# A change to a kernel

A Trainium2 kernel in raw Bass. Each change is traced through the code before it is run; then its result is given, and at the end why.

## The inputs

From the reference program:

~~~python
kernel_name = 'mk_seq_preln_d1_jaxref_r8_f3d498'
_drawn_inputs = setup_inputs
def setup_inputs(seed: int=0):
    np.random.seed(seed)
    _w = jnp.asarray
    def _L0_attn_setup():
        import jax, jax.numpy as jnp
        import numpy as np
        DIM_IN, DIM_K, DIM_V, N_QUERY = (128, 128, 128, 8)
        def _kaiming_uniform(key, shape):
            fan_in = shape[-2] if len(shape) > 1 else shape[-1]
            gain = 1.0 / np.sqrt(3.0)
            bound = gain * np.sqrt(3.0 / fan_in)
            return jax.random.uniform(key, shape, jnp.float32, -bound, bound)
        key = jax.random.key(seed)
        kx, kq, kk, kv, ko = jax.random.split(key, 5)
        x = jax.random.normal(kx, (4, 256, DIM_IN), dtype=jnp.float32)
        proj_q = _kaiming_uniform(kq, (N_QUERY, DIM_IN, DIM_K))
        proj_k = _kaiming_uniform(kk, (DIM_IN, DIM_K))
        proj_v = _kaiming_uniform(kv, (DIM_IN, DIM_V))
        proj_o = _kaiming_uniform(ko, (N_QUERY, DIM_IN, DIM_V))
        return {'x': x, 'proj_q': proj_q, 'proj_k': proj_k, 'proj_v': proj_v, 'proj_o': proj_o}
    _L0_attn_in = _L0_attn_setup()
    def _L0_ffn_setup():
        import jax, jax.numpy as jnp
        import numpy as np
        EMBED = 128
        D_FF = 4 * EMBED
        N_EXPERTS = 8
        TOP_K = 2
        B, S = (2, 128)
        key = jax.random.key(seed)
        ks = jax.random.split(key, 10)
        sc_d = 1.0 / np.sqrt(EMBED)
        sc_h = 1.0 / np.sqrt(D_FF)
        return {'inputs': jax.random.normal(ks[0], (B, S, EMBED), jnp.float32), 'rw1': jax.random.normal(ks[1], (EMBED, D_FF), jnp.float32) * sc_d, 'rb1': jnp.zeros((D_FF,), jnp.float32), 'rw2': jax.random.normal(ks[2], (D_FF, N_EXPERTS), jnp.float32) * sc_h, 'rb2': jnp.zeros((N_EXPERTS,), jnp.float32), 'W1': jax.random.normal(ks[3], (N_EXPERTS, EMBED, D_FF), jnp.float32) * sc_d, 'b1': jnp.zeros((N_EXPERTS, D_FF), jnp.float32), 'W2': jax.random.normal(ks[4], (N_EXPERTS, D_FF, EMBED), jnp.float32) * sc_h, 'b2': jnp.zeros((N_EXPERTS, EMBED), jnp.float32)}
    _L0_ffn_in = _L0_ffn_setup()
    _d = {'L0_attn_x': _L0_attn_in['x'], 'L0_attn_proj_q': _L0_attn_in['proj_q'], 'L0_attn_proj_k': _L0_attn_in['proj_k'], 'L0_attn_proj_v': _L0_attn_in['proj_v'], 'L0_attn_proj_o': _L0_attn_in['proj_o'], 'L0_ffn_rw1': _L0_ffn_in['rw1'], 'L0_ffn_rb1': _L0_ffn_in['rb1'], 'L0_ffn_rw2': _L0_ffn_in['rw2'], 'L0_ffn_rb2': _L0_ffn_in['rb2'], 'L0_ffn_W1': _L0_ffn_in['W1'], 'L0_ffn_b1': _L0_ffn_in['b1'], 'L0_ffn_W2': _L0_ffn_in['W2'], 'L0_ffn_b2': _L0_ffn_in['b2']}
    _x0 = _d['L0_attn_x']
    _d['L0_attn_x'] = jax.random.normal(jax.random.fold_in(jax.random.key(seed), 1), (2, 2048, 128), dtype=_x0.dtype)
    del _x0
    return _d
def setup_inputs(seed=0):
    import zlib
    import numpy as np
    out = dict(_drawn_inputs(seed))
    spreads = {'L0_ffn_rb1': (0.0, 0.1),
     'L0_ffn_rb2': (0.0, 0.1),
     'L0_ffn_b1': (0.0, 0.1),
     'L0_ffn_b2': (0.0, 0.1)}
    factors = {}
    for name, (base, spread) in spreads.items():
        noise = np.random.default_rng([zlib.crc32(name.encode()), seed]).standard_normal(out[name].shape)
        drawn = base * np.exp(spread * noise) if base else spread * noise
        out[name] = jnp.asarray(drawn.astype(out[name].dtype))
    for name, factor in factors.items():
        out[name] = (out[name] * factor).astype(out[name].dtype)
    return out
~~~

## The kernel

This version passes the check below. Parts that the changes do not touch are left out, as marked.

~~~python
import numpy as np
B, N, D = 2, 2048, 128
HEADS = 8
P = 128
EPS = 1e-5
FF = 512
EXPERTS = 8
CH = 512
TPC = CH // P
TPB = N // P
CPB = N // CH
GPB = CPB * HEADS
TILES = B * TPB
CHUNKS = B * CPB
FT = FF // P
HI, LO = 0, 1
GR = 64
def attention(nc, t):
# ... lines 19 to 23 left out
    ds = bass.ds
    x_sb, ident = t["x_sb"], t["ident"]
    SP = 96
    YW = D + 2
    AHEAD = 3
    PV_LAG = 3
    AT_COPY, AT_O, AT_Y, AT_G, AT_MAX = 4, 3, 6, 10, 14
    PREP = 5
# ... lines 32 to 37 stand in the diff
            return ctx.enter_context(nc.sbuf_tensor(name, shape, dt))
        def pb(name, shape):
            return ctx.enter_context(nc.psum_tensor(name, shape, f32))
# ... lines 41 to 46 stand in the diff
        a_hl = sb("a_hl", [P, HEADS, 2, D], f32r)
        a_cur = sb("a_cur", [P, 2, 2, D], f32r)
        m_hl = sb("m_hl", [P, 2, HEADS, YW], f32r)
        bn = sb("bn", [P, TPB, 6])
        mv = sb("mv", [P, TPB, 2])
        mhalf = sb("mhalf", [P, TPB])
        rstd = sb("rstd", [P, TPB])
        xn = sb("xn", [P, TPB, D])
        val_hl = sb("val_hl", [P, B, 2, TPB, D], f32r)
        key_hl = sb("key_hl", [P, B, 2, N], f32r)
        spare = val_hl[:, B - 1, :, :, :].rearrange("p a (i h) d -> p (a i) h d", h=HEADS)
        lhs_hl, woT_hl = spare[:, 0:2, :, :], spare[:, 2:4, :, :]
        new_hi = sb("new_hi", [P, 2, CH], f32r)
        new_lo = sb("new_lo", [P, CH], f32r)
        q_hl = sb("q_hl", [P, 2, 2, CH], f32r)
# ... lines 62 to 69 stand in the diff
        st = pb("st", [P, 2, CH])
        mp = pb("mp", [P, 2, CH])
        ob = pb("ob", [P, 2, CH])
        wb = pb("wb", [P, 2, CH])
        s_x, s_w = sem("x_loaded"), sem("w_loaded")
        s_b2c, s_ffn = sem("b2_cleared"), sem("ffn_loaded")
        s_id0, s_id = sem("ident_cleared"), sem("ident_ready")
        s_mh, s_pad, s_pick = sem("mhalf_ready"), sem("pad_cleared"), sem("m_pick_ready")
# ... lines 78 to 84 stand in the diff
        s_xt, s_xhi, s_xlo = sem("xn_transposed"), sem("xT_hi"), sem("xT_lo")
        s_ac = sem("a_copied")
        s_q, s_nhi, s_nlo = sem("queries_done"), sem("new_hi_ready"), sem("new_lo_ready")
        s_chi, s_clo = sem("q_hi_copied"), sem("q_lo_copied")
        s_mp, s_mx, s_nm = sem("max_scores"), sem("tile_max"), sem("row_max")
        s_mt, s_row = sem("max_transposed"), sem("shift_in_q")
        s_st, s_hi, s_lo = sem("scores_done"), sem("exp_hi"), sem("exp_lo")
# ... lines 92 to 98 stand in the diff
            for b in range(B):
                if b > 0:
                    sp.wait_ge(s_x, 16 * b)
                sp.dma_start(x_sb[:, b * TPB:(b + 1) * TPB, :],
                             t["x"][b, :, :].rearrange("(n p) d -> p n d", p=P)).then_inc(s_x, 16)
            sp.dma_start(t["rw1_raw"][:, :], t["rw1"]).then_inc(s_ffn, 16)
            sp.dma_start(t["rw2_sb"][:, :, :], t["rw2"].rearrange("(f p) e -> p f e", p=P)).then_inc(s_ffn, 16)
            sp.dma_start(t["bias_raw"][0:EXPERTS * FT, :],
# ... lines 107 to 118 left out
        def _(pool):
            pool.memset(ident[:, :], 0.0).then_inc(s_id0, 1)
# ... lines 121 to 123 left out
            pool.affine_select(out=ident[:, :], in_=ident[:, :], compare_op=ALU.not_equal, fill=1.0,
                               base=0, pattern=[[-1, P]], channel_multiplier=1).then_inc(s_id, 1)
            pool.memset(pad[:, :, :], 0.0).then_inc(s_pad, 1)
            pool.memset(m_hl[:, :, :, D:YW].bitcast(f32), 0.0).then_inc(s_pick, 1)
            pool.wait_ge(s_mh, 1)
            def copy_a(head, parity):
                pool.tensor_copy(a_cur[:, parity, :, :].rearrange("p a n -> p (a n)"),
                                 a_hl[:, ds(head, 1), :, :].bitcast(f32)
                                 .rearrange("p h a n -> p (h a n)")).then_inc(s_ac, 1)
            def phase(G, head, parity):
                pool.wait_ge(s_q, G + 1)
                pool.sem_inc(s_pass, 1)
                copy_a(head, parity)
            def power(b):
# ... lines 138 to 147 stand in the diff
                        power(b + 1)
                    if b + 1 == B:
                        stop = min(stop, GPB - 2)
                    with pool.Fori(0, (stop - start) // 2) as i:
                        phase(b * GPB + start + i * 2, (i * 2 + start + 2) & (HEADS - 1), 0)
                        phase(b * GPB + start + i * 2 + 1, (i * 2 + start + 3) & (HEADS - 1), 1)
            pool.wait_ge(s_q, B * GPB)
        @block.scalar
        def _(act):
# ... lines 157 to 180 stand in the diff
                act.activation(new_hi[:, k % 2, :], wb[:, 0, :], ACT.Copy).then_inc(s_nhi, 1)
            def copy_q_hi(G, k):
                act.wait_ge(s_nhi, G + 1)
                act.activation(q_hl[:, k % 2, HI, :], new_hi[:, k % 2, :].bitcast(f32),
                               ACT.Copy).then_inc(s_chi, 1)
            def shift_row(G, k):
                act.wait_ge(s_mt, G + 1)
                act.activation(q_hl[SP:SP + 1, k % 2, HI, :], wb[SP:SP + 1, 1, :],
                               ACT.Copy).then_inc(s_row, 1)
            def exps(G, tile, fresh=False):
# ... lines 191 to 193 left out
                act.activation(pf[:, tile % 4, :], st[:, tile % 2, :], ACT.Exp)
                act.activation(pt_hl[:, tile % 4, HI, :], st[:, tile % 2, :], ACT.Exp).then_inc(s_hi, 1)
            def o_hi(G, p):
                act.wait_ge(s_pv, (G + 1) * TPB)
                act.activation(oT_hl[:, HI, :], ob[:, p, :], ACT.Copy).then_inc(s_ohi, 1)
            def phase(G, p, first=False, following=True, queries=True, prep=0, togo=0):
                q = 1 - p
                for s in range(TPB):
                    exps(G, s, fresh=first and s < 4)
                    if s == AT_O and not first:
                        o_hi(G - 1, q)
                    if s == AT_COPY and following:
                        copy_q_hi(G + 1, q)
                    if s == AT_G and queries:
# ... lines 208 to 221 stand in the diff
            shift_row(0, 0)
            for b in range(B):
                phase(b * GPB, 0, first=b == 0)
                with act.Fori(0, (GPB - 1 - PREP) // 2) as i:
                    phase(b * GPB + i * 2 + 1, 1)
                    phase(b * GPB + i * 2 + 2, 0)
                for togo in range(PREP, 0, -1):
                    phase((b + 1) * GPB - togo, togo % 2, following=togo > 1 or b + 1 < B,
                          queries=togo > 2 or b + 1 < B, prep=(b + 1) % B, togo=togo)
            o_hi(B * GPB - 1, 1)
        @block.vector
        def _(dve):
            def low(out, x, hi):
# ... lines 235 to 258 stand in the diff
            def copy_q_lo(G, k):
                dve.wait_ge(s_nlo, G + 1)
                dve.tensor_copy(q_hl[:, k % 2, LO, :], new_lo[:, :].bitcast(f32)).then_inc(s_clo, 1)
            def tile_max(G, k, n):
                dve.wait_ge(s_mp, G * TPB + n + 1)
                dve.tensor_reduce(mx[:, k, n // CPB, n % CPB:n % CPB + 1], mp[:, n % 2, :], AX.X,
                                  ALU.max).then_inc(s_mx, 1)
            def row_max(G, k):
                dve.wait_ge(s_mx, (G + 1) * TPB)
                dve.tensor_reduce(pad[:, :, SP], mx[:, k, :, :], AX.X, ALU.max,
                                  negate=True).then_inc(s_nm, 1)
            def exp_lo(G, tile):
                dve.wait_ge(s_hi, G * TPB + tile + 1)
                low(pt_hl[:, tile % 4, LO, :], pf[:, tile % 4, :], pt_hl[:, tile % 4, HI, :])\
                    .then_inc(s_lo, 1)
            def o_lo(G, p):
                dve.wait_ge(s_ohi, G + 1)
                low(oT_hl[:, LO, :], ob[:, p, :], oT_hl[:, HI, :]).then_inc(s_olo, 1)
            def y_add(G, tile0):
                dve.wait_ge(s_y, G + 1)
                units = wb[:, :, 0:2 * YW].rearrange("p c (u w) -> p c u w", w=YW)
                dve.reciprocal(rcp[:, :].rearrange("p (c u) -> p c u", u=2),
                               units[:, :, :, D]).then_inc(s_rcp, 1)
                dve.wait_ge(s_rcp, G + 1)
                for u in range(TPC):
                    tok = x_sb[:, ds(tile0 + u, 1), :].rearrange("p a d -> p (a d)")
                    last = dve.scalar_tensor_tensor(tok, units[:, u // 2, u % 2, 0:D],
                                                    rcp[:, u:u + 1], tok, ALU.mult, ALU.add)
                last.then_inc(s_yadd, 1)
            def stats(b, n):
                last = dve.bn_stats(bn[:, n, :], x_sb[:, b * TPB + n, :])
                if n == TPB - 1:
                    last.then_inc(s_bn, 1)
            def mean_var(b, half):
                dve.wait_ge(s_bn, b + 1)
                for n in range(half * TPB // 2, (half + 1) * TPB // 2):
                    last = dve.bn_aggr(mv[:, n, :], bn[:, n, :])
                if half == 1:
                    last.then_inc(s_mv, 1)
# ... lines 298 to 300 left out
            def normalise(b, n):
                dve.wait_ge(s_rstd, b + 1)
                last = dve.tensor_scalar(xn[:, n, :], x_sb[:, b * TPB + n, :],
                                         mv[:, n, 0:1], rstd[:, n:n + 1], ALU.subtract, ALU.mult)
                if n % TPC == TPC - 1:
                    last.then_inc(s_xn, 1)
            def set_one(b, c):
                dve.wait_ge(s_xn, b * CPB + c + 1)
                dve.memset(xn[:, c * TPC:(c + 1) * TPC, SP:SP + 1], 1.0).then_inc(s_one, 1)
            def val_lo(b, c):
                dve.wait_ge(s_vhi, b * CPB + c + 1)
                low(val_hl[:, b, LO, c * TPC:(c + 1) * TPC, :], xn[:, c * TPC:(c + 1) * TPC, :],
# ... lines 313 to 319 stand in the diff
                    stats(b, s)
                if togo == 4 and s < 2:
                    mean_var(b, s)
                if togo == 4 and s == 2:
                    add_eps(b)
                n = (4 - togo) * TPB + s - AT_NORM
                if 0 <= n < TPB:
                    normalise(b, n)
                if n > 0 and n % TPC == 0 and n <= TPB:
                    set_one(b, n // TPC - 1)
                for c in range(CPB):
                    if (togo, s) == AT_VLO[c]:
                        val_lo(b, c)
                    if (togo, s - 2) == AT_XT[c]:
                        key_lo(b, c)
            def phase(G, p, tile0, first=False, following=True, queries=True, prep=0, togo=0):
                q = 1 - p
                for s in range(TPB):
# ... lines 338 to 344 left out
                    elif not first:
                        exp_lo(G - 1, TPB - 1)
                    if n == TPB - 1 and following:
                        row_max(G + 1, q)
                    if s == AT_O and not first:
                        o_lo(G - 1, q)
                    if s == AT_COPY and following:
                        copy_q_lo(G + 1, q)
                    if s == AT_Y and not first:
# ... lines 354 to 359 stand in the diff
            for n in range(TPB):
                stats(0, n)
# ... lines 362 to 383 stand in the diff
                last_chunk = TPB - TPC
                phase(b * GPB, 0, T0 - TPC, first=b == 0)
                with dve.Fori(0, (GPB - 1 - PREP) // 2) as i:
                    phase(b * GPB + i * 2 + 1, 1, T0 + (i & last_chunk))
                    phase(b * GPB + i * 2 + 2, 0, T0 + (i & last_chunk))
                for togo in range(PREP, 0, -1):
                    phase((b + 1) * GPB - togo, togo % 2, T0 + last_chunk,
                          following=togo > 1 or b + 1 < B, queries=togo > 2 or b + 1 < B,
                          prep=(b + 1) % B, togo=togo)
            exp_lo(B * GPB - 1, TPB - 1)
            o_lo(B * GPB - 1, 1)
            y_add(B * GPB - 1, B * TPB - TPC)
        @block.tensor
        def _(pe):
            def product(out, lhs, rhs, start, stop):
# ... lines 399 to 427 stand in the diff
                pe.wait_ge(s_ac, G + 1)
                product(wb[:, 0, :], lambda a: a_cur[:, k % 2, a, :],
                        lambda a: key_hl[:, b, a, ds(col, CH)], True, True).then_inc(s_q, 1)
            def max_scores(b, G, k, n, fresh=False):
                if n == 0:
                    pe.wait_ge(s_nhi, G + 1)
                if not (fresh and n < 2):
                    pe.wait_ge(s_mx, G * TPB + n - 1)
                unit, c = n // CPB, n % CPB
                pe.matmul(mp[:, n % 2, :], new_hi[:, k % 2, unit * P:(unit + 1) * P],
                          key_hl[:, b, HI, c * CH:(c + 1) * CH], start=True, stop=True).then_inc(s_mp, 1)
            def max_transposes(G):
                pe.wait_ge(s_nm, G + 1)
                for u in range(TPC):
                    last = pe.transpose(wb[:, 1, u * P:(u + 1) * P], pad[:, u, :], ident[:, :])
                last.then_inc(s_mt, 1)
            def scores(b, G, p, tile, fresh=False):
# ... lines 445 to 449 left out
                product(st[:, tile % 2, :], lambda a: key_hl[:, b, a, tile * P:(tile + 1) * P],
                        lambda a: q_hl[:, p, a, :], True, True).then_inc(s_st, 1)
            def pv(b, G, p, tile):
                pe.wait_ge(s_lo, G * TPB + tile + 1)
                product(ob[:, p, :], lambda a: val_hl[:, b, a, tile, :],
                        lambda a: pt_hl[:, tile % 4, a, :],
                        tile == 0, tile == TPB - 1).then_inc(s_pv, 1)
            def project(G, head):
                pe.wait_ge(s_olo, G + 1)
                for u in range(TPC):
                    last = product(wb[:, u // 2, u % 2 * YW:(u % 2 + 1) * YW],
                                   lambda a: oT_hl[:, a, u * P:(u + 1) * P],
                                   lambda a: m_hl[:, a, ds(head, 1), :].rearrange("p h w -> p (h w)"),
                                   True, True)
                last.then_inc(s_y, 1)
            def phase(batches, G, p, head, col, first=False, following=True, queries_=True,
# ... lines 466 to 468 left out
                for s in range(TPB):
                    scores(b, G, p, s, fresh=first and s < 2)
                    n = s + AHEAD
                    if n < TPB and following:
                        max_scores(after, G + 1, q, n)
                    elif n >= TPB and queries_:
                        max_scores(after2, G + 2, p, n - TPB)
# ... lines 476 to 481 stand in the diff
                    for c in range(CPB):
                        if prep and (togo, s) == AT_XT[c]:
                            if s > AT_G:
                                pe.wait_ge(s_nlo, G + 3)
# ... lines 486 to 491 stand in the diff
                        if prep and togo in (2, 3):
# ... lines 493 to 509 stand in the diff
            queries(0, 1, 1, 0)
            for n in range(TPB):
# ... lines 512 to 519 stand in the diff
                with pe.Fori(0, (GPB - 1 - PREP) // 2) as i:
                    phase(here, b * GPB + i * 2 + 1, 1, (i * 2) & (HEADS - 1),
                          ((i + 1) & (TPB - TPC)) * P)
                    phase(here, b * GPB + i * 2 + 2, 0, (i * 2 + 1) & (HEADS - 1),
                          ((i + 2) & (TPB - TPC)) * P)
                following = (b + 1) % B
                for togo in range(PREP, 0, -1):
                    phase((b, b, following if togo == 1 else b, following if togo <= 2 else b),
                          (b + 1) * GPB - togo, togo % 2, (-togo - 1) % HEADS,
                          0 if togo <= 2 else N - CH, following=togo > 1 or b + 1 < B,
                          queries_=togo > 2 or b + 1 < B, prep=following, togo=togo)
            for tile in range(TPB - PV_LAG, TPB):
                pv(B - 1, B * GPB - 1, 1, tile)
            project(B * GPB - 1, HEADS - 1)
def experts(nc, t):
# ... lines 535 to 540 left out
    x_sb, ident = t["x_sb"], t["ident"]
# ... lines 542 to 548 left out
    with ExitStack() as ctx:
        def sb(name, shape, dt=f32):
            return ctx.enter_context(nc.sbuf_tensor(name, shape, dt))
        def pb(name, shape):
            return ctx.enter_context(nc.psum_tensor(name, shape, f32))
        def sem(name):
            return ctx.enter_context(nc.semaphore(name))
# ... lines 556 to 558 left out
        b2_hl = sb("b2_hl", [GR, 2, D], f32r)
# ... lines 560 to 568 left out
        xn = sb("xn2", [P, CH])
        xT_hl = sb("xT_hl", [P, 2, 2, CH], f32r)
        rh = sb("rh", [P, FT, CH])
        sT = sb("sT", [EXPERTS, CH])
# ... lines 573 to 585 left out
        gT = sb("gT", [GR, 2, CH], f32r)
        gbc = sb("gbc", [P, 2, CH])
        tt = sb("tt", [P, 4, CH])
        h_hl = sb("h_hl", [P, RING, 2, CH], f32r)
        y_sb = sb("y_sb", [P, CH])
        zb = pb("zb", [P, 4, CH])
        yb = pb("yb", [P, CH])
        gb = pb("gb", [P, CH])
        mb = pb("mb", [P, 2, CH])
        s_pad, s_se0, s_se1, s_sel = sem("gpad_cleared"), sem("sel_cleared"), sem("sel_half"), sem("sel_ready")
        s_iu, s_io, s_mh = sem("iota_made"), sem("iota_ready"), sem("mhalf_ready2")
        s_pass = sem("passed2")
        s_bt, s_bias = sem("bias_transposed"), sem("bias_ready")
        s_rwhi, s_rwlo = sem("rw1_hi"), sem("rw1_lo")
        s_b2hi, s_b2lo = sem("b2_hi"), sem("b2_lo")
        s_w1hi, s_w1lo, s_w2hi, s_w2lo = sem("w1_hi"), sem("w1_lo"), sem("w2_hi"), sem("w2_lo")
        s_bn, s_mv, s_ve, s_rstd, s_xn = (sem(n) for n in (
            "bn_stats2", "mean_var2", "var_eps2", "rstd_ready2", "xn_ready2"))
        s_xt, s_xhi, s_xlo = sem("x_transposed"), sem("xT_hi"), sem("xT_lo")
        s_r, s_rh, s_s, s_sT = sem("router_z"), sem("router_h"), sem("scores_done2"), sem("sT_ready")
        s_st, s_s8, s_top, s_idx, s_idf = (sem(n) for n in (
            "scores_transposed", "scores_ready", "top_ready", "idx_ready", "idxf_ready"))
        s_eq, s_mask, s_sh, s_e8, s_em, s_gs, s_gr, s_g = (sem(n) for n in (
            "equal_ready", "mask_ready", "shifted_ready", "gate_exp", "gate_masked", "gate_sum",
            "gate_rcp", "gates_ready"))
        s_gt, s_ghi, s_glo = sem("gates_transposed"), sem("gT_hi"), sem("gT_lo")
        s_gb, s_gbc = sem("gate_spread"), sem("gbc_ready")
        s_z, s_tt, s_hhi, s_hlo, s_w2 = (sem(n) for n in (
            "z_done", "tt_ready", "h_hi", "h_lo", "second_done"))
        s_y, s_ysb, s_yt, s_yadd = sem("y_chunk"), sem("y_in_sbuf"), sem("y_transposed"), sem("y_added2")
        s_out = sem("out_stored")
        block = ctx.enter_context(nc.Block())
        @block.sync
        def _(sp):
            out = t["out"].rearrange("b n d -> (b n) d")
            with sp.Fori(0, CHUNKS) as c:
                sp.wait_ge(s_yadd, c + 1)
                sp.dma_start(out[ds(c * CH, CH), :].rearrange("(u p) d -> p u d", p=P),
# ... lines 624 to 626 left out
        def _(pool):
# ... lines 628 to 633 left out
            pool.memset(gpad[:, :, :], 0.0).then_inc(s_pad, 1)
# ... lines 635 to 646 left out
            for raw, hl, hi, lo in ((w1_raw, w1_hl, s_w1hi, s_w1lo), (w2_raw, w2_hl, s_w2hi, s_w2lo)):
                for e in range(EXPERTS):
                    pool.wait_ge(hi, e + 1)
                    pool.tensor_tensor(hl[:, LO, e, :], raw[:, e, :], hl[:, HI, e, :].bitcast(f32),
                                       ALU.subtract).then_inc(lo, 1)
# ... lines 652 to 654 left out
        def _(act):
            act.activation(rw1_hl[:, HI, :], rw1_raw[:, :], ACT.Copy).then_inc(s_rwhi, 1)
            act.activation(b2_hl[:, HI, :], b2_raw[:, :], ACT.Copy).then_inc(s_b2hi, 1)
            act.wait_ge(s_bt, 1)
            act.activation(biasT[:, :], gb[:, 0:NB], ACT.Copy).then_inc(s_bias, 1)
            act.wait_ge(s_bias, 1)
            def x_hi(C, q):
                act.wait_ge(s_xt, C + 1)
                act.activation(xT_hl[:, q, HI, :], mb[:, 0, :], ACT.Copy).then_inc(s_xhi, 1)
# ... lines 664 to 667 left out
            def score(C):
                act.wait_ge(s_s, C + 1)
                act.activation(sT[:, :], mb[0:EXPERTS, 0, :], ACT.Copy).then_inc(s_sT, 1)
# ... lines 671 to 673 left out
            def gate_hi(C, q):
                act.wait_ge(s_gt, C + 1)
                act.activation(gT[:, q, :], mb[0:GR, 1, :], ACT.Copy).then_inc(s_ghi, 1)
            def gate_copy(C, e):
                act.wait_ge(s_gb, C * EXPERTS + e + 1)
                act.activation(gbc[:, e % 2, :], gb[:, :], ACT.Copy).then_inc(s_gbc, 1)
            x_hi(0, 0)
            for e in range(EXPERTS):
                act.activation(w1_hl[:, HI, e, :], w1_raw[:, e, :], ACT.Copy).then_inc(s_w1hi, 1)
# ... lines 683 to 685 left out
            for e in range(EXPERTS):
                act.activation(w2_hl[:, HI, e, :], w2_raw[:, e, :], ACT.Copy).then_inc(s_w2hi, 1)
# ... lines 688 to 690 left out
            def phase(C, p, prep=True, first=False):
                q = 1 - p
                for k in range(SLOTS):
                    act.wait_ge(s_tt, C * SLOTS + k + 1)
                    if not (first and k < RING):
# ... lines 696 to 699 left out
                    if k == 2 and not first:
                        act.wait_ge(s_y, C)
                        act.activation(y_sb[:, :], yb[:, :], ACT.Copy).then_inc(s_ysb, 1)
# ... lines 703 to 716 left out
            phase(0, 0, first=True)
# ... lines 718 to 722 left out
            act.activation(y_sb[:, :], yb[:, :], ACT.Copy).then_inc(s_ysb, 1)
        @block.vector
        def _(dve):
            def low(out, x, hi, done):
                dve.tensor_tensor(out, x, hi.bitcast(f32), ALU.subtract).then_inc(done, 1)
            def tile(C, u):
                return x_sb[:, ds(C * TPC + u, 1), :].rearrange("p a d -> p (a d)")
            def moments(C, step):
                if step == 0:
                    for u in range(TPC):
                        last = dve.bn_stats(bn[:, u, :], tile(C, u))
                    last.then_inc(s_bn, 1)
                if step == 1:
                    dve.wait_ge(s_bn, C + 1)
                    dve.sem_inc(s_pass, 1)
                    for u in range(TPC):
                        last = dve.bn_aggr(mv[:, u, :], bn[:, u, :])
                    last.then_inc(s_mv, 1)
# ... lines 741 to 743 left out
            def normalise(C, u):
                if u == 0:
                    dve.wait_ge(s_rstd, C + 1)
                dve.tensor_scalar(xn[:, u * D:(u + 1) * D], tile(C, u), mv[:, u, 0:1],
                                  rstd[:, u:u + 1], ALU.subtract, ALU.mult).then_inc(s_xn, 1)
            def x_lo(C, q):
                dve.wait_ge(s_xhi, C + 1)
                low(xT_hl[:, q, LO, :], mb[:, 0, :], xT_hl[:, q, HI, :], s_xlo)
            def over(a):
                return a.to_broadcast([P, TPC, EXPERTS])
            def gates(C, step):
# ... lines 755 to 760 left out
                if step == 1:
                    dve.wait_ge(s_s8, C + 1)
                    dve.sem_inc(s_pass, 1)
                    for u in range(TPC):
                        last = dve.max(top[:, u, :], s8[:, u, :])
                    last.then_inc(s_top, 1)
                if step == 2:
                    dve.wait_ge(s_top, C + 1)
                    dve.tensor_tensor(shifted[:, :, :], s8[:, :, :], over(top[:, :, 0:1]),
                                      ALU.subtract).then_inc(s_sh, 1)
                    for u in range(TPC):
                        last = dve.max_index(idx[:, u, :], top[:, u, :], s8[:, u, :])
                    last.then_inc(s_idx, 1)
# ... lines 774 to 801 left out
            def gate_lo(C, q):
                dve.wait_ge(s_ghi, C + 1)
                rows = slice(32, 32 + EXPERTS)
                low(gT[rows, q, :], mb[rows, 1, :], gT[rows, q, :], s_glo)
# ... lines 806 to 808 left out
            low(rw1_hl[:, LO, :], rw1_raw[:, :], rw1_hl[:, HI, :], s_rwlo)
            dve.wait_ge(s_b2hi, 1)
            low(b2_hl[:, LO, :], b2_raw[:, :], b2_hl[:, HI, :], s_b2lo)
# ... lines 812 to 814 left out
            dve.wait_ge(s_pad, 1)
# ... lines 816 to 825 left out
            def hidden_lo(C, k):
                dve.wait_ge(s_hhi, C * SLOTS + k + 1)
                dve.scalar_tensor_tensor(h_hl[:, k % RING, LO, :], tt[:, k % 4, :], 0.0,
                                         h_hl[:, k % RING, HI, :].bitcast(f32), ALU.max,
                                         ALU.subtract).then_inc(s_hlo, 1)
# ... lines 831 to 834 left out
            def phase(C, p, prep=True, first=False):
                q = 1 - p
                for k in range(SLOTS):
# ... lines 838 to 843 left out
                    elif not first:
                        hidden_lo(C - 1, SLOTS - 1)
                    if k == LAG + 1 and not first:
# ... lines 847 to 858 left out
            phase(0, 0, first=True)
# ... lines 860 to 866 left out
        def _(pe):
            def product(out, lhs, rhs, start, stop):
                pe.matmul(out, lhs(HI), rhs(HI), start=start, stop=False)
                pe.matmul(out, lhs(HI), rhs(LO), start=False, stop=False)
                return pe.matmul(out, lhs(LO), rhs(HI), start=False, stop=stop)
            pe.transpose(gb[:, 0:NB], bias_raw[:, :], ident[0:NB, 0:NB]).then_inc(s_bt, 1)
            def x_transposes(C):
                pe.wait_ge(s_xn, (C + 1) * TPC)
                for u in range(TPC):
                    last = pe.transpose(mb[:, 0, u * P:(u + 1) * P], xn[:, u * D:(u + 1) * D], ident[:, :])
                last.then_inc(s_xt, 1)
            def router(C, q, f):
                if f == 0:
                    pe.wait_ge(s_xlo, C + 1)
                if f >= 2:
                    pe.wait_ge(s_rh, C * FT + f - 1)
                product(mb[:, f % 2, :], lambda a: rw1_hl[:, a, f * P:(f + 1) * P],
                        lambda a: xT_hl[:, q, a, :], True, True).then_inc(s_r, 1)
            def score(C):
                pe.wait_ge(s_rh, (C + 1) * FT)
                for f in range(FT):
                    last = pe.matmul(mb[0:EXPERTS, 0, :], rw2[:, f, :], rh[:, f, :],
                                     start=f == 0, stop=f == FT - 1)
                last.then_inc(s_s, 1)
            def score_transposes(C):
                pe.wait_ge(s_sT, C + 1)
                pe.sem_inc(s_pass, 1)
                for u in range(TPC):
                    last = pe.transpose(mb[:, 1, u * EXPERTS:(u + 1) * EXPERTS],
                                        sT[:, u * P:(u + 1) * P], ident[0:EXPERTS, 0:EXPERTS])
                last.then_inc(s_st, 1)
            def gate_transposes(C):
                pe.wait_ge(s_g, C + 1)
                for u in range(TPC):
                    last = pe.transpose(mb[:, 1, u * P:(u + 1) * P], gpad[:, u, :], ident[:, :])
                last.then_inc(s_gt, 1)
# ... lines 903 to 908 left out
            def first_product(C, p, k, first):
                if k % FT == 0 and first:
                    pe.wait_ge(s_w1lo, k // FT + 1)
                if not (first and k < 4):
                    pe.wait_ge(s_tt, C * SLOTS + k - 3)
                product(zb[:, k % 4, :], lambda a: w1_hl[:, a, k // FT, k % FT * P:(k % FT + 1) * P],
                        lambda a: xT_hl[:, p, a, :], True, True).then_inc(s_z, 1)
            def second_product(C, k, first):
                if k % FT == 0 and first:
                    pe.wait_ge(s_w2lo, k // FT + 1)
                if k == 0 and not first:
                    pe.wait_ge(s_ysb, C)
                pe.wait_ge(s_hlo, C * SLOTS + k + 1)
                product(yb[:, :], lambda a: w2_hl[:, a, k // FT, k % FT * D:(k % FT + 1) * D],
                        lambda a: h_hl[:, k % RING, a, :], k == 0, False).then_inc(s_w2, 1)
            def finish(C, p):
                pe.matmul(yb[:, :], b2_hl[:, HI, :], gT[:, p, :], start=False, stop=False)
                pe.matmul(yb[:, :], b2_hl[:, LO, :], gT[:, p, :], start=False, stop=True).then_inc(s_y, 1)
            def y_transposes(C):
                pe.wait_ge(s_ysb, C + 1)
                for u in range(TPC):
                    last = pe.transpose(mb[:, 1, u * P:(u + 1) * P], y_sb[:, u * P:(u + 1) * P], ident[:, :])
                last.then_inc(s_yt, 1)
            def phase(C, p, prep=True, first=False):
                q = 1 - p
                for k in range(SLOTS):
                    first_product(C, p, k, first)
                    if k % FT == 1 and k + FT < SLOTS:
                        spread(C, p, k // FT + 1)
                    if k >= LAG:
                        second_product(C, k - LAG, first)
                    elif not first:
# ... lines 941 to 943 left out
                    if k == LAG + 1 and not first:
                        y_transposes(C - 1)
                    if prep:
                        if k == AT_XT:
                            x_transposes(C + 1)
                        for f in range(FT):
                            if k == AT_R[f]:
                                if f == 1 and not first:
# ... lines 952 to 961 left out
            x_transposes(0)
# ... lines 963 to 972 left out
            phase(0, 0, first=True)
# ... lines 974 to 981 left out
def build(nc, t):
# ... lines 983 to 985 left out
    with ExitStack() as ctx:
        t["x_sb"] = ctx.enter_context(nc.sbuf_tensor("x_sb", [P, TILES, D], f32))
        t["ident"] = ctx.enter_context(nc.sbuf_tensor("ident", [P, P], f32))
        for name, shape in (("w1_raw", [P, EXPERTS, FF]), ("w2_raw", [P, EXPERTS, FF]),
                            ("rw1_raw", [P, FF]), ("rw2_sb", [P, FT, EXPERTS]),
                            ("bias_raw", [(EXPERTS + 1) * FT, P]), ("rb2_sb", [P, EXPERTS]),
                            ("b2_raw", [GR, D])):
# ... lines 993 to 995 left out
_INS = {"L0_attn_x": "x", "L0_attn_proj_q": "wq", "L0_attn_proj_k": "wk", "L0_attn_proj_v": "wv",
        "L0_attn_proj_o": "wo", "L0_ffn_rw1": "rw1", "L0_ffn_rb1": "rb1", "L0_ffn_rw2": "rw2",
        "L0_ffn_rb2": "rb2", "L0_ffn_W1": "W1", "L0_ffn_b1": "b1", "L0_ffn_W2": "W2", "L0_ffn_b2": "b2"}
def kernel(**inputs):
# ... lines 1000 to 1008 left out
    t["out"] = nc.dram_tensor("out", (B, N, D), mybir.dt.float32, kind="ExternalOutput").ap()
    build(nc, t)
    return run(nc, [arrays], core_ids=[0]).results[0]["out"]
~~~

## The check

Each version is built for the chip and then run in the instruction-level simulator with its race detector on. The run must end, and the outputs must be finite and agree with the reference within bounds. A version can fail by a data race, a semaphore race, a deadlock, NaN or inf, wrong values, a read of memory that it has not written, or a refusal by the build. The simulator fills memory that was never written with NaN and refuses most reads of bytes that still belong to an earlier tile.

## Change 1, to the kernel above

~~~diff
--- before.py
+++ after.py
@@ -32,6 +32,7 @@
     AT_XT = ((4, 13), (3, 1), (3, 13), (2, 1))
     AT_VHI = ((4, 11), (4, 15), (3, 3), (3, 7))
     AT_VLO = ((3, 8), (2, 8), (1, 2), (1, 8))
+    AT_WO, AT_M, AT_FIRST_VLO = 1, 6, (None, 5, 9, 11)
     AT_NORM = 5
     with ExitStack() as ctx:
         def sb(name, shape, dt=f32):
@@ -41,6 +42,7 @@
         def sem(name):
             return ctx.enter_context(nc.semaphore(name))
         wkv_raw = sb("wkv_raw", [P, 2, D])
+        wo_raw = sb("wo_raw", [P, HEADS, D])
         lhs_f = sb("lhs_f", [P, HEADS, D])
         kv_f = sb("kv_f", [P, 2, D])
         kv_hl = sb("kv_hl", [P, 2, 2, D], f32r)
@@ -62,8 +64,7 @@
         mx = sb("mx", [P, 2, TPC, CPB])
         pad = sb("pad", [P, TPC, P])
         pf = sb("pf", [P, 4, CH])
-        raw = pf[:, :, :].rearrange("p (i c) (h d) -> p i (c h) d", i=2, d=D)
-        wq_raw, wo_raw = raw[:, 0, :, :], raw[:, 1, :, :]
+        wq_raw = pf[:, 0:2, :].rearrange("p c (h d) -> p (c h) d", d=D)
         pt_hl = sb("pt_hl", [P, 4, 2, CH], f32r)
         oT_hl = sb("oT_hl", [P, 2, CH], f32r)
         rcp = sb("rcp", [P, TPC])
@@ -78,7 +79,9 @@
         s_pass = sem("passed")
         s_wt, s_wf = sem("weights_transposed"), sem("weights_reduced")
         s_whi, s_wlo = sem("weights_hi"), sem("weights_lo")
-        s_am, s_amhi, s_amlo = sem("folded"), sem("folded_hi"), sem("folded_lo")
+        s_a, s_ahi, s_alo = sem("a_folded"), sem("a_hi"), sem("a_lo")
+        s_wo, s_wot, s_wohi, s_wolo = sem("wo_loaded"), sem("wo_transposed"), sem("wo_hi"), sem("wo_lo")
+        s_m, s_mhi, s_mlo = sem("m_folded"), sem("m_hi"), sem("m_lo")
         s_bn, s_mv, s_ve = sem("bn_stats"), sem("mean_var"), sem("var_eps")
         s_rstd, s_xn, s_one = sem("rstd_ready"), sem("xn_ready"), sem("xn_one")
         s_vhi, s_vlo = sem("val_hi"), sem("val_lo")
@@ -92,7 +95,11 @@
         s_pv, s_ohi, s_olo = sem("pv_done"), sem("o_hi"), sem("o_lo")
         s_y, s_rcp, s_yadd = sem("y_done"), sem("rcp_ready"), sem("y_added")
         def xt_bank(b, c):
-            return c % 2 if b == 0 else 0
+            if b == 0:
+                return (wb if c < 2 else ob)[:, c % 2, :]
+            return wb[:, 0, :]
+        def by_head(banks):
+            return banks[:, :, :].rearrange("p c (h d) -> p (c h) d", d=D)
         block = ctx.enter_context(nc.Block())
         @block.sync
         def _(sp):
@@ -138,10 +145,8 @@
                 pool.wait_ge(s_ve, b + 1)
                 pool.tensor_tensor(rstd[:, :], mv[:, :, 1], mhalf[:, :], ALU.pow).then_inc(s_rstd, 1)
             power(0)
-            pool.wait_ge(s_amhi, 1)
-            pool.wait_ge(s_amlo, 1)
-            copy_a(0, 0)
-            copy_a(1, 1)
+            pool.wait_ge(s_ahi, 2)
+            pool.wait_ge(s_alo, 1)
             for b in range(B):
                 for part, (start, stop) in enumerate(((0, GPB - PREP + 1), (GPB - PREP + 1, GPB))):
                     if part == 1 and b + 1 < B:
@@ -157,24 +162,21 @@
             act.dma_start(wkv_raw[:, 0, :], t["wk"]).then_inc(s_w, 16)
             act.dma_start(wkv_raw[:, 1, :], t["wv"]).then_inc(s_w, 16)
             act.dma_start(wq_raw[:, :, :], t["wq"].rearrange("h d k -> d h k")).then_inc(s_w, 16)
-            act.dma_start(wo_raw[:, :, :], t["wo"].rearrange("h d v -> d h v")).then_inc(s_w, 16)
+            act.dma_start(wo_raw[:, :, :], t["wo"].rearrange("h d v -> d h v")).then_inc(s_wo, 16)
             act.wait_ge(s_wf, 1)
             act.activation(lhs_hl[:, HI, :, :], lhs_f[:, :, :], ACT.Copy)
-            act.activation(kv_hl[:, HI, :, :], kv_f[:, :, :], ACT.Copy)
-            act.activation(woT_hl[:, HI, :, :], mp[:, :, :].rearrange("p c (h d) -> p (c h) d", d=D),
-                           ACT.Copy).then_inc(s_whi, 1)
-            act.wait_ge(s_am, 1)
-            act.activation(a_hl[:, :, HI, :], st[:, :, :].rearrange("p c (h d) -> p (c h) d", d=D),
-                           ACT.Copy)
-            act.activation(m_hl[:, HI, :, 0:D], ob[:, :, :].rearrange("p c (h d) -> p (c h) d", d=D),
-                           ACT.Copy).then_inc(s_amhi, 1)
+            act.activation(kv_hl[:, HI, :, :], kv_f[:, :, :], ACT.Copy).then_inc(s_whi, 1)
+            def split_a():
+                act.wait_ge(s_a, 1)
+                act.activation(a_cur[:, :, HI, :], by_head(st)[:, 0:2, :], ACT.Copy).then_inc(s_ahi, 1)
+                act.activation(a_hl[:, :, HI, :], by_head(st), ACT.Copy).then_inc(s_ahi, 1)
             def val_hi(b, c):
                 act.wait_ge(s_one, b * CPB + c + 1)
                 act.activation(val_hl[:, b, HI, c * TPC:(c + 1) * TPC, :],
                                xn[:, c * TPC:(c + 1) * TPC, :], ACT.Copy).then_inc(s_vhi, 1)
             def xt_hi(b, c):
                 act.wait_ge(s_xt, b * CPB + c + 1)
-                act.activation(key_hl[:, b, HI, c * CH:(c + 1) * CH], wb[:, xt_bank(b, c), :],
+                act.activation(key_hl[:, b, HI, c * CH:(c + 1) * CH], xt_bank(b, c),
                                ACT.Copy).then_inc(s_xhi, 1)
             def new_queries_hi(G, k):
                 act.wait_ge(s_q, G + 1)
@@ -208,14 +210,21 @@
                         new_queries_hi(G + 2, p)
                     if s == AT_MAX and following:
                         shift_row(G + 1, q)
+                    if first and s == AT_WO + 1:
+                        act.wait_ge(s_wot, 1)
+                        act.activation(woT_hl[:, HI, :, :], by_head(wb), ACT.Copy).then_inc(s_wohi, 1)
+                    if first and s == AT_M + 1:
+                        act.wait_ge(s_m, 1)
+                        act.activation(m_hl[:, HI, :, 0:D], by_head(wb), ACT.Copy).then_inc(s_mhi, 1)
                     for c in range(CPB):
                         if prep and (togo, s) == AT_VHI[c]:
                             val_hi(prep, c)
                         if prep and (togo, s - 1) == AT_XT[c]:
                             xt_hi(prep, c)
             for c in range(CPB):
+                xt_hi(0, c)
                 val_hi(0, c)
-                xt_hi(0, c)
+            split_a()
             new_queries_hi(0, 0)
             copy_q_hi(0, 0)
             new_queries_hi(1, 1)
@@ -235,24 +244,24 @@
                 return dve.tensor_tensor(out, x, hi.bitcast(f32), ALU.subtract)
             dve.wait_ge(s_pick, 1)
             dve.memset(m_hl[SP:SP + 1, HI, :, D:D + 1].bitcast(f32), 1.0).then_inc(s_pick, 1)
-            dve.wait_ge(s_wt, 1)
-            for h in range(HEADS):
-                src = st[:, h // TPC, h % TPC * D:(h % TPC + 1) * D]
-                dve.tensor_scalar(lhs_f[:, h, :], src, src[:, SP:SP + 1], None, ALU.subtract)
-            for n in range(2):
-                src = wb[:, 0, n * D:(n + 1) * D]
-                last = dve.tensor_scalar(kv_f[:, n, :], src, src[:, SP:SP + 1], None, ALU.subtract)
-            last.then_inc(s_wf, 1)
-            dve.wait_ge(s_whi, 1)
-            low(lhs_hl[:, LO, :, :], lhs_f[:, :, :], lhs_hl[:, HI, :, :])
-            low(kv_hl[:, LO, :, :], kv_f[:, :, :], kv_hl[:, HI, :, :])
-            low(woT_hl[:, LO, :, :], mp[:, :, :].rearrange("p c (h d) -> p (c h) d", d=D),
-                woT_hl[:, HI, :, :]).then_inc(s_wlo, 1)
-            dve.wait_ge(s_amhi, 1)
-            low(a_hl[:, :, LO, :], st[:, :, :].rearrange("p c (h d) -> p (c h) d", d=D), a_hl[:, :, HI, :])
-            low(m_hl[:, LO, :, 0:D], ob[:, :, :].rearrange("p c (h d) -> p (c h) d", d=D),
-                m_hl[:, HI, :, 0:D]).then_inc(s_amlo, 1)
-            dve.wait_ge(s_pad, 1)
+            def reduce_weights():
+                dve.wait_ge(s_wt, 1)
+                for h in range(HEADS):
+                    src = by_head(st)[:, h, :]
+                    dve.tensor_scalar(lhs_f[:, h, :], src, src[:, SP:SP + 1], None, ALU.subtract)
+                for n in range(2):
+                    src = wb[:, 0, n * D:(n + 1) * D]
+                    last = dve.tensor_scalar(kv_f[:, n, :], src, src[:, SP:SP + 1], None, ALU.subtract)
+                last.then_inc(s_wf, 1)
+            def weights_lo():
+                dve.wait_ge(s_whi, 1)
+                low(lhs_hl[:, LO, :, :], lhs_f[:, :, :], lhs_hl[:, HI, :, :])
+                low(kv_hl[:, LO, :, :], kv_f[:, :, :], kv_hl[:, HI, :, :]).then_inc(s_wlo, 1)
+            def a_lo():
+                dve.wait_ge(s_ahi, 1)
+                low(a_cur[:, :, LO, :], by_head(st)[:, 0:2, :], a_cur[:, :, HI, :]).then_inc(s_ac, 2)
+                dve.wait_ge(s_ahi, 2)
+                low(a_hl[:, :, LO, :], by_head(st), a_hl[:, :, HI, :]).then_inc(s_alo, 1)
             def new_queries_lo(G, k):
                 dve.wait_ge(s_nhi, G + 1)
                 low(new_lo[:, :], wb[:, 0, :], new_hi[:, k % 2, :]).then_inc(s_nlo, 1)
@@ -313,7 +322,7 @@
                     val_hl[:, b, HI, c * TPC:(c + 1) * TPC, :]).then_inc(s_vlo, 1)
             def key_lo(b, c):
                 dve.wait_ge(s_xhi, b * CPB + c + 1)
-                low(key_hl[:, b, LO, c * CH:(c + 1) * CH], wb[:, xt_bank(b, c), :],
+                low(key_hl[:, b, LO, c * CH:(c + 1) * CH], xt_bank(b, c),
                     key_hl[:, b, HI, c * CH:(c + 1) * CH]).then_inc(s_xlo, 1)
             def prepare(b, togo, s):
                 if togo == 5:
@@ -354,6 +363,14 @@
                         y_add(G - 1, tile0)
                     if s == AT_G and queries:
                         new_queries_lo(G + 2, p)
+                    if first and s == AT_WO + 2:
+                        dve.wait_ge(s_wohi, 1)
+                        low(woT_hl[:, LO, :, :], by_head(wb), woT_hl[:, HI, :, :]).then_inc(s_wolo, 1)
+                    if first and s == AT_M + 2:
+                        dve.wait_ge(s_mhi, 1)
+                        low(m_hl[:, LO, :, 0:D], by_head(wb), m_hl[:, HI, :, 0:D]).then_inc(s_mlo, 1)
+                    if first and s in AT_FIRST_VLO:
+                        val_lo(0, AT_FIRST_VLO.index(s))
                     if prep:
                         prepare(prep, togo, s)
             dve.wait_ge(s_x, 16)
@@ -362,22 +379,27 @@
             mean_var(0, 0)
             mean_var(0, 1)
             add_eps(0)
+            reduce_weights()
             for c in range(CPB):
                 for n in range(c * TPC, (c + 1) * TPC):
                     normalise(0, n)
                 set_one(0, c)
+                if c == 1:
+                    weights_lo()
             for c in range(CPB):
-                val_lo(0, c)
                 key_lo(0, c)
+            a_lo()
             new_queries_lo(0, 0)
             copy_q_lo(0, 0)
             dve.wait_ge(s_clo, 1)
+            dve.wait_ge(s_pad, 1)
             new_queries_lo(1, 1)
             for n in range(TPB):
                 tile_max(0, 0, n)
             row_max(0, 0)
             for n in range(AHEAD):
                 tile_max(1, 1, n)
+            val_lo(0, 0)
             dve.wait_ge(s_x, 16 * B)
             for b in range(B):
                 T0 = b * TPB
@@ -399,29 +421,36 @@
                 pe.matmul(out, lhs(HI), rhs(HI), start=start, stop=False)
                 pe.matmul(out, lhs(HI), rhs(LO), start=False, stop=False)
                 return pe.matmul(out, lhs(LO), rhs(HI), start=False, stop=stop)
-            pe.wait_ge(s_id, 1)
-            pe.wait_ge(s_w, 64)
-            for h in range(HEADS):
-                cols = slice(h % TPC * D, (h % TPC + 1) * D)
-                pe.transpose(st[:, h // TPC, cols], wq_raw[:, h, :], ident[:, :])
-                pe.transpose(mp[:, h // TPC, cols], wo_raw[:, h, :], ident[:, :])
-            for n in range(2):
-                last = pe.transpose(wb[:, 0, n * D:(n + 1) * D], wkv_raw[:, n, :], ident[:, :])
-            last.then_inc(s_wt, 1)
-            pe.wait_ge(s_wlo, 1)
-            for h in range(HEADS):
-                cols = slice(h % TPC * D, (h % TPC + 1) * D)
-                product(st[:, h // TPC, cols], lambda a: lhs_hl[:, a, h, :], lambda a: kv_hl[:, a, 0, :],
-                        True, True)
-                last = product(ob[:, h // TPC, cols], lambda a: kv_hl[:, a, 1, :],
-                               lambda a: woT_hl[:, a, h, :], True, True)
-            last.then_inc(s_am, 1)
-            pe.wait_ge(s_amlo, 1)
-            pe.wait_ge(s_pick, 2)
+            def weight_transposes():
+                pe.wait_ge(s_id, 1)
+                pe.wait_ge(s_w, 3 * 16)
+                for h in range(HEADS):
+                    pe.transpose(by_head(st)[:, h, :], wq_raw[:, h, :], ident[:, :])
+                for n in range(2):
+                    last = pe.transpose(wb[:, 0, n * D:(n + 1) * D], wkv_raw[:, n, :], ident[:, :])
+                last.then_inc(s_wt, 1)
+            def fold_a():
+                pe.wait_ge(s_wlo, 1)
+                for h in range(HEADS):
+                    last = product(by_head(st)[:, h, :], lambda a: lhs_hl[:, a, h, :],
+                                   lambda a: kv_hl[:, a, 0, :], True, True)
+                last.then_inc(s_a, 1)
+            def wo_transposes():
+                pe.wait_ge(s_wo, 16)
+                pe.wait_ge(s_nlo, 2)
+                for h in range(HEADS):
+                    last = pe.transpose(by_head(wb)[:, h, :], wo_raw[:, h, :], ident[:, :])
+                last.then_inc(s_wot, 1)
+            def fold_m():
+                pe.wait_ge(s_wolo, 1)
+                for c in range(2):
+                    last = product(wb[:, c, :], lambda a: kv_hl[:, a, 1, :],
+                                   lambda a: woT_hl[:, a, c * TPC:(c + 1) * TPC, :], True, True)
+                last.then_inc(s_m, 1)
             def x_transposes(b, c):
                 pe.wait_ge(s_one, b * CPB + c + 1)
                 for u in range(TPC):
-                    last = pe.transpose(wb[:, xt_bank(b, c), u * P:(u + 1) * P], xn[:, c * TPC + u, :],
+                    last = pe.transpose(xt_bank(b, c)[:, u * P:(u + 1) * P], xn[:, c * TPC + u, :],
                                         ident[:, :])
                 last.then_inc(s_xt, 1)
             def queries(b, G, k, col):
@@ -476,6 +505,8 @@
                     if s >= PV_LAG:
                         if b != before and s == PV_LAG:
                             pe.wait_ge(s_vlo, (b + 1) * CPB)
+                        if first and (s - PV_LAG) % TPC == 0:
+                            pe.wait_ge(s_vlo, (s - PV_LAG) // TPC + 1)
                         pv(b, G, p, s - PV_LAG)
                     elif not first:
                         pv(before, G - 1, q, TPB - PV_LAG + s)
@@ -486,6 +517,10 @@
                             else:
                                 pe.wait_ge(s_xlo, prep * CPB + c)
                             x_transposes(prep, c)
+                    if first and s == AT_WO:
+                        wo_transposes()
+                    if first and s == AT_M:
+                        fold_m()
                     if s == AT_Y and not first:
                         if following:
                             pe.wait_ge(s_nlo, G + 2)
@@ -493,17 +528,23 @@
                             pe.wait_ge(s_xlo, prep * CPB + 8 - 2 * togo)
                         project(G - 1, head)
                     if s == AT_G and queries_:
-                        if not first:
+                        if first:
+                            pe.wait_ge(s_mlo, 1)
+                            pe.wait_ge(s_pick, 2)
+                        else:
                             pe.wait_ge(s_yadd, G)
                         queries(after2, G + 2, p, col)
                     if s == AT_MAX and following:
                         if not first and not queries_:
                             pe.wait_ge(s_yadd, G)
                         max_transposes(G + 1)
-            for c in range(CPB):
-                if c >= 2:
-                    pe.wait_ge(s_xlo, c - 1)
-                x_transposes(0, c)
+            weight_transposes()
+            pe.wait_ge(s_wf, 1)
+            x_transposes(0, 0)
+            x_transposes(0, 1)
+            fold_a()
+            x_transposes(0, 2)
+            x_transposes(0, 3)
             pe.wait_ge(s_xlo, CPB)
             queries(0, 0, 0, 0)
             pe.wait_ge(s_nlo, 1)
@@ -512,8 +553,8 @@
                 max_scores(0, 0, 0, n, fresh=True)
             for n in range(AHEAD):
                 max_scores(0, 1, 1, n)
-            pe.wait_ge(s_vlo, CPB)
             max_transposes(0)
+            pe.wait_ge(s_alo, 1)
             for b in range(B):
                 here = (b, b, b, b)
                 phase((max(b - 1, 0), b, b, b), b * GPB, 0, HEADS - 1, 0, first=b == 0)
~~~

### Trace

1. Hunks in order.
   - `AT_WO, AT_M, AT_FIRST_VLO` are added.
   - `wo_raw` becomes its own SBUF tensor (4 KiB per partition); `wq_raw` is `pf[:, 0:2, :]`.
   - `s_am*` splits into `s_a/s_ahi/s_alo`, `s_wo/s_wot/s_wohi/s_wolo`, `s_m/s_mhi/s_mlo`.
   - `xt_bank` returns a PSUM slice: `wb` banks 0, 1, then `ob` banks 0, 1 for b=0; `by_head` is added.
   - Pool drops its first two `copy_a` calls and waits `s_ahi` 2, `s_alo` 1.
   - ACT: `wo` DMA on `s_wo`; `split_a`; wo and M work moves into phase 0; `xt_hi` precedes `val_hi`.
   - DVE: `reduce_weights`, `weights_lo`, `a_lo`; `val_lo(0, c)` is deferred; the `s_pad` wait moves.
   - PE: `weight_transposes`, `fold_a`, `wo_transposes`, `fold_m`; new `s_vlo`, `s_mlo`, `s_pick`, `s_alo` waits.

2. Space. The printed SBUF tensors sum to about 199 KiB per partition with `wo_raw`, against roughly 208 usable. PSUM still has four pairs of banks, 8 in all. Both fit.

3. Loads. `s_w` now counts wk, wv and wq, so `pe.wait_ge(s_w, 3 * 16)` needs all three. `wo_raw` is first read after `pe.wait_ge(s_wo, 16)`. `wq_raw` occupies 2 × 512 = 8 × 128 words of `pf`; `exps` writes `pf` only after the scores, long after `s_wt`. Closed.

4. Setup order. PE fills `st` and `wb` bank 0, then `s_wt`. DVE reaches `reduce_weights` after `add_eps` and raises `s_wf`. PE waits `s_wf` 1 before `x_transposes(0, 0)` overwrites `wb` bank 0. Does `fold_a` block the transposes that DVE needs? It waits `s_wlo`, raised in `weights_lo` after `set_one(0, 1)`; that needs only `s_whi`, which ACT raises before any `xt_hi`. `x_transposes(0, 1)` needs `s_one` 2, raised earlier. No cycle.

5. Keys. ACT `xt_hi(0, c)` and DVE `key_lo(0, c)` use the same bank, but DVE waits `s_xhi` c+1. While DVE reads `wb` bank 0, ACT may read bank 1: different banks. `queries(0, 0, 0, 0)` writes `wb` bank 0 after `pe.wait_ge(s_xlo, CPB)`. `ob` is next written by `pv`, later still. Closed.

6. `a_cur` and `s_ac`. ACT writes HI for heads 0 and 1, DVE writes LO and raises `s_ac` by 2. `queries(0)` and `queries(1)` wait 1 and 2. Pool's first increment follows `s_q >= 1` and `s_alo`, so it takes 2 to 3, which `queries(2)` awaits. Shapes are `[P, 2, 128]` on both sides. Pool reads `a_hl` after both halves are marked. No semaphore ambiguity.

7. Bank use inside that split. ACT issues
   `act.activation(a_cur[:, :, HI, :], by_head(st)[:, 0:2, :], ACT.Copy).then_inc(s_ahi, 1)` and at once
   `act.activation(a_hl[:, :, HI, :], by_head(st), ACT.Copy).then_inc(s_ahi, 1)`.
   DVE issues `dve.wait_ge(s_ahi, 1)` and then `low(a_cur[:, :, LO, :], by_head(st)[:, 0:2, :], ...)`. Heads 0 and 1 are columns 0 to 255 of `st` bank 0. ACT's second copy reads heads 0 to 7, which starts in bank 0 on the same 128 partitions. Does anything keep the two reads apart? `s_ahi` 1 comes from ACT's first copy only; the wait for 2 stands after DVE's first `low`. Nothing orders them.

8. Timing of that overlap. Before `split_a`, ACT's last setup work is `xt_hi(0, 3)` and `val_hi(0, 3)`; DVE's `key_lo(0, 3)` needs only `s_xhi` 4. DVE is therefore likely at the `s_ahi` wait when ACT finishes the first copy, and both engines then read `st` bank 0 together. The Trainium skill's "PSUM — Partial Sum Buffer" says two engines on one bank and quadrant collide, that a ScalarE read against a VectorE read is included, and that readers mostly get wrong data. This pair has no data dependence, so only a bank rule objects to it.

9. Contrast with other paired reads. `new_queries_lo` waits `s_nhi` after ACT's read of `wb` bank 0, `o_lo` waits `s_ohi`, and `woT_hl` LO waits `s_wohi`; in each, ACT has left the bank. Step 7 is the one new place where ACT returns to a bank while DVE holds it.

10. Reuse of `st`. The first scores follow `pe.wait_ge(s_alo, 1)`, which follows both ACT reads and both DVE reads. `max_scores` uses `mp`, free of setup data now. Closed.

11. Wo and M in phase 0. At s=1 PE runs `wo_transposes` into both `wb` banks, after `s_nlo` 2 (bank 0 drained). Bank 1 was read by `shift_row(0, 0)`, which writes `q_hl`; the waits at the head of `scores` are left out, so that ordering is not printed. ACT at s=2 copies, DVE at s=3 raises `s_wolo`; PE at s=6 folds after it. ACT at s=7, DVE at s=8 raises `s_mlo`; PE at s=10 waits it before `queries` writes `wb` bank 0, and `max_transposes(1)` comes at s=14. `project(0)` reads `m_hl` in phase 1, with `s_pick` 2 also waited.

12. Deadlock there? DVE at s=8 needs `max_scores(0, 1, 1, 11)`, issued by PE at s=8, and ACT's s=7, which needs `fold_m` of PE s=6 and `pv` tile 3 of the same trip. PE at s=6 needs only DVE's s=3 and low part of tile 3. All precede the s=10 wait. No cycle.

13. Values. `val_lo(0, 0)` runs before the loop, then c=1, 2, 3 at DVE s=5, 9, 11. PE wants `s_vlo` 1, 2, 3, 4 at s=3, 7, 11, 15. Each is earlier on DVE. `xn` still holds batch 0, since batch 1 is normalised only in the closing phases. `lhs_hl` and `woT_hl` lie in batch 1's half of `val_hl`, written long after both folds.

14. `fold_m` operand. The moving slice `[P, 4, 128]` is 512 contiguous words into a 512-word bank, which fits one matmul; the per-head sums are unchanged. `s_pad` is still waited before `row_max` first writes `pad`.

15. Weighing. Data order, counters and values close on the printed lines. One open fault stands: ACT's full copy out of `st` and DVE's first `low` in `a_lo` read bank 0 with nothing between them. If the check counts read against read as a bank conflict, the forecast is a failure there, early and before the first scores; if it counts only pairs with a write, the version should pass. The fault is real by the chip's rule, so a bank conflict is the likelier first failure, with notable doubt.

Verdict before the run: it fails with a data race (chance of passing: 45 in 100).

### Result

The version failed with a data race.

~~~text
PsumBankConflict: PSUM bank conflict (core 0): DVE READ(st) and the earlier Activation READ(st) both use PSUM bank 0, partitions 0-31, and nothing orders them: the earlier instruction is Activation instruction #16 and engine DVE is only synchronized with Activation instructions through #15.
Prior Instruction I-238 : ACT Activation out=[dt.float32r@a_hl_set:[[2048, 128], [256, 8], [1, 128]]] in=[dt.float32@st_set:[[1024, 128], [1, 1024]], 0, 1, 0] func=ActivationFunctionType.Copy  update:S[a_hi]++1
Current Instruction I-1709 : DVE TensorTensor out=[dt.float32r@a_cur_set+128:[[512, 128], [256, 2], [1, 128]]] in=[dt.float32@st_set:[[1024, 128], [1, 256]], dt.float32@a_cur_set:[[512, 128], [256, 2], [1, 128]]] op=AluOpType.subtract  update:S[a_copied]+=2
~~~

## Trying a fix

Step 7 found it: Activation instruction #16, I-238, is the `a_hl` copy; DVE's I-1709, the first `low` in `a_lo`, has waited only through #15. ACT must wait for `s_ac` 2 before #16, which keeps the early `a_cur` path.

~~~diff
--- before.py
+++ after.py
@@ -170,4 +170,5 @@
                 act.wait_ge(s_a, 1)
                 act.activation(a_cur[:, :, HI, :], by_head(st)[:, 0:2, :], ACT.Copy).then_inc(s_ahi, 1)
+                act.wait_ge(s_ac, 2)
                 act.activation(a_hl[:, :, HI, :], by_head(st), ACT.Copy).then_inc(s_ahi, 1)
             def val_hi(b, c):
~~~

DVE's first `low` raises `s_ac` by 2 after its read, so ACT returns to `st` only then; the second `low` still waits for `s_ahi` 2. DVE's first wait needs only ACT's first copy, so no cycle forms. Pool's later `s_ac` increments follow `s_ahi` 2 and so this wait. The other paired reads are already ordered. What remains is a second fault hidden by the first, likely in phase 0 near left-out waits. Chance of passing: 87 in 100.

The patched version passed the check.

The pass confirms that ordering ACT's second copy after DVE's first `low` is enough for the check; the patched version was not run on a chip. The patch cures the fault. It gives up the overlap of that copy with the `low`. Waiting for `s_ahi` 2 before the first `low` would also mend it, but would put the low halves of `a_cur` behind the full copy. The second fault that the forecast allowed for did not show.

## Why change 1 failed

Two engines must not use one PSUM bank and quadrant at once, even read against read: the message and the Trainium skill's "PSUM — Partial Sum Buffer" say so. Before the change, DVE's `low` into `a_hl` read `st` only after `s_amhi`, which ACT raised after its one copy of the folded product out of `st`. That page measures ScalarE-read with VectorE-read as an error, mostly with wrong data, so a chip could return wrong data here; this kernel was not run there.

The trace in hindsight. Step 7 decided it, and it holds: the pair, the bank and the missing order match the message.

Step 12 is false in "PE at s=6 needs only DVE's s=3 and low part of tile 3": PE also issues `max_scores` with n = 9 there, which waits for `s_mx` at 16 + 9 - 1 = 24, and the scores of tile 6. Those come from earlier tile work, and the patched version shows no deadlock.

Step 15 left open whether read against read counts; the message settles that it does. Step 8's timing was a guess the verdict did not need. Step 11 rested on the unprinted head of `scores` for bank 1; step 12 rested partly on unprinted DVE loop lines.

To carry over. When one PSUM copy with a single signal is split into two copies with a signal each, check whether the second copy returns to a bank and quadrant which the first signal has released to another engine. If it does, the two engines' uses need an order between them, even if both only read.
